# A change to a kernel

A Trainium2 kernel in raw Bass. Each change is traced through the code before it is run; then its result is given, and at the end why.

## The inputs

The reference program's inputs, by name, type and shape:

~~~text
x: float32 [4, 512, 128]
ctx_1024: float32 [4, 154, 128]
mask_SxS2_bk1: bool [512, 154]
mask_BxS2_bf0: bool [4, 154]
L0_attn_W_q: float32 [128, 128]
L0_attn_b_q: float32 [128]
L0_attn_W_k: float32 [128, 128]
L0_attn_b_k: float32 [128]
L0_attn_W_v: float32 [128, 128]
L0_attn_b_v: float32 [128]
L0_attn_W_o: float32 [128, 128]
L0_attn_b_o: float32 [128]
L0_xattn_Wq: float32 [128, 128]
L0_xattn_bq: float32 [128]
L0_xattn_Wk: float32 [128, 128]
L0_xattn_bk: float32 [128]
L0_xattn_Wv: float32 [128, 128]
L0_xattn_bv: float32 [128]
L0_xattn_Wo: float32 [128, 128]
L0_xattn_bo: float32 [128]
L0_ffn_Wg: float32 [8, 128]
L0_ffn_W1: float32 [8, 128, 512]
L0_ffn_b1: float32 [8, 512]
L0_ffn_W2: float32 [8, 512, 128]
L0_ffn_b2: float32 [8, 128]
L1_attn_Wq: float32 [128, 128]
L1_attn_bq: float32 [128]
L1_attn_Wk: float32 [128, 128]
L1_attn_bk: float32 [128]
L1_attn_Wv: float32 [128, 128]
L1_attn_bv: float32 [128]
L1_attn_Wo: float32 [128, 128]
L1_attn_bo: float32 [128]
L1_attn_rel_k: float32 [257, 8]
L1_attn_rel_v: float32 [257, 8]
L1_xattn_Wq: float32 [128, 128]
L1_xattn_bq: float32 [128]
L1_xattn_Wk: float32 [128, 128]
L1_xattn_bk: float32 [128]
L1_xattn_Wv: float32 [128, 128]
L1_xattn_bv: float32 [128]
L1_xattn_Wo: float32 [128, 128]
L1_xattn_bo: float32 [128]
L1_ffn_g1: float32 [128]
L1_ffn_g2: float32 [128]
L1_ffn_wq: float32 [128, 1024]
L1_ffn_wk: float32 [128, 256]
L1_ffn_wv: float32 [128, 256]
L1_ffn_wo: float32 [1024, 128]
L1_ffn_router_w: float32 [128, 8]
L1_ffn_router_b: float32 [8]
L1_ffn_w1: float32 [8, 128, 256]
L1_ffn_w2: float32 [8, 128, 256]
L1_ffn_w3: float32 [8, 256, 128]
~~~

## The kernel

This version passes the check below. Parts that the changes do not touch are left out, as marked.

~~~python
from contextlib import ExitStack
import concourse.bass as bass
from concourse import mybir
ALU = mybir.AluOpType
ACT = mybir.ActivationFunctionType
AX = mybir.AxisListType
F32 = mybir.dt.float32
BF16 = mybir.dt.bfloat16
P = 128
B = 4
S = 512
NT = S // P
# ... lines 13 to 19 left out
GR = P // NG4
# ... lines 21 to 35 left out
HQ, HKV, KD = 16, 4, 64
NG = HQ // HKV
NU = S // DK
# ... lines 39 to 46 left out
COLB = ["A_bq", "B_bq", "B_bk", "D_bq", "D_bk", "E_bq", "E_bk"]
# ... lines 48 to 54 left out
        self.parts = []
# ... lines 56 to 69 left out
def decoder(nc, t, out, last="G"):
# ... lines 71 to 73 left out
    with ctx:
# ... lines 75 to 78 left out
        ps = ctx.enter_context(nc.psum_tensor("ps", [P, 8, 512], F32))
# ... lines 80 to 87 left out
        cpick = sb("cpick", [P, 2, P], BF16)
        cmask = sb("cmask", [P, 2, P], BF16)
# ... lines 90 to 125 left out
        xn = sb("xn", [P, NT, P])
# ... lines 127 to 136 left out
        q_t = sb("q_t", [P, S])
        tmp = sb("tmp", [P, S])
# ... lines 139 to 152 left out
        def cut(n):
            used[0] += n
            assert used[0] <= ARENA, used[0]
            return arena[:, used[0] - n:used[0]]
# ... lines 157 to 164 left out
        SH = [{n: sem(f"s_{n}{i}") for n in ("x", "ctx", "xn", "var", "root", "tr", "xT", "ch", "wo")} for i in range(2)]
        NLN = (3, NX3)
        NNORM = (3, [0, 1, 2, 3][NX3])
        NWO = (2, 1 + (NX3 > 0))
        DH = dict(A=(0, 0), B=(0, 1), C=(0, 2), E=(1, 0), F=(1, 1), G=(1, 2))
        s_aq, s_akv, s_aqr, s_akvr, s_akvp, s_abd, s_aout, s_aao, s_aT, s_aTc = map(sem, (
# ... lines 171 to 173 left out
        XA["B"] = XA["E"] = {n: sem(f"s_x_{n}") for n in (
                "kv", "kt", "vrep", "kbd", "vs", "qp", "qt", "mask", "sc", "top", "mt", "mT", "mTc", "st", "exp", "acc", "sum", "pv", "o")}
# ... lines 176 to 179 left out
        TX = dict(kt=cut(KP), kbd=cut(HG * KP), vs=cut(NPER * P), vrep=cut(NPER * P), bmask=cut(NT * KP // 2),
                  top=cut(NT * H), kcol=cut(NPER), gate=cut(NT), open=cut(NT), r=cut(S), kt4=cut(S), v4=cut(S))
        X_KEEP = used[0]
        TX.update(**{f"pt{z}{g}": cut(S) for z in range(2) for g in range(NG4)})
        X_END = used[0]
        xin = cut(NT * P).rearrange("p (i n) -> p i n", i=NT)
# ... lines 186 to 192 left out
        TA = dict(qf=cut(S), kf=cut(S), v1=cut(NT * AW), bd=cut(AW), den=cut(NT * H), ao=cut(S))
        amask_in, kmask_in = (cut(NT * KS).bitcast(mybir.dt.int32).rearrange("p (t k) -> p t k", k=KS) for _ in range(2))
        causal_in = cut(4 * P).rearrange("p (a n) -> p a n", n=P)
        assert used[0] <= X_END
        used[0] = X_END + NT * P
        TX.update(**{f"acc{g}": cut(S) for g in range(NG4)})
        assert used[0] <= ARENA - E1 * P
        used[0] = X_END + NT * P
        xmask_in = cut(2 * KP).rearrange("p (t k) -> p t k", k=KP)
        selw = cut(NPER * P // 2).bitcast(BF16).rearrange("p (j c) -> p j c", c=P)
        assert used[0] <= ARENA - E1 * P
        def turn(k, b, per=NLN):
            if k == "D":
# ... lines 206 to 212 stand in the diff
            for _ in range(0 if k == "G" and b + 1 < B else FILL[k][0]):
                nc.tensor.matmul(ps[:, FILL[k][1], :].rearrange("p (a n) -> p a n", a=NT), identb[:, :],
                                 identb[:, :].unsqueeze(1).to_broadcast([P, NT, P]), start=True, stop=True)
            for i in range(NT):
                pe.wait_ge(s["xn"], at * NT + i + 1)
                ins = nc.tensor.transpose(ps[:, 0, i * P:(i + 1) * P], src[:, i, :], c["ident"])
            ins.then_inc(s["tr"], 1)
            pe.wait_ge(s["xT"], at + 1)
        def act_transpose(act, b, k):
            ph, at = turn(k, b)
            act.wait_ge(SH[ph]["tr"], at + 1)
            nc.scalar.copy(xnT[:, :], ps[:, 0, :]).then_inc(SH[ph]["xT"], 1)
        def dve_norm(dve, ch, b, k, keep=None, src=x, dst=xn):
            ph, at = turn(k, b, NNORM)
            s = SH[ph]
            landed = []
            for i in range(NT):
                if ch.parts and i % 2 == 0:
                    ch.wait(ch.parts[i // 2])
                landed.append(ch.mark(nc.vector.bn_stats(stats[:, i, :], src[:, i, :])))
            ch.parts = []
# ... lines 234 to 240 left out
            if k == "F":
# ... lines 242 to 244 left out
            dve.wait_ge(s["root"], at + 1)
            ch(nc.vector.reciprocal(rstd[:, 0:n], root[:, 0:n]))
            for i in range(NT):
                ins = nc.vector.tensor_scalar(dst[:, i, :], src[:, i, :], mv[:, i, 0:1], rstd[:, i:i + 1],
                                        ALU.subtract, ALU.mult)
                if keep is None:
                    ins.then_inc(s["xn"], 1)
            if keep is not None:
                keep(ins)
        def act_root(act, b, k, then=None):
            ph, at = turn(k, b, NNORM)
# ... lines 256 to 258 left out
            act.wait_ge(SH[ph]["var"], at + 1)
# ... lines 260 to 263 left out
        def pe_project(pe, b, ph, g, wo):
            for i in range(NT):
                nc.tensor.matmul(ps[:, OB[ph, g], i * P:(i + 1) * P], aoT[:, i * P:(i + 1) * P], wo,
                                 start=False, stop=True, skip_group_check=True).then_inc(SH[ph]["wo"], 1)
        def pe_bias(ph, g, bo):
            nc.tensor.matmul(ps[:, OB[ph, g], :].rearrange("p (i n) -> p i n", i=NT), c["ones"][0:1, :],
                             row[bo][0:1, :].unsqueeze(1).to_broadcast([1, NT, P]), start=True, stop=False,
                             skip_group_check=True)
        def dve_residual(dve, ch, b, ph, g, src=x, dst=x):
            dve.wait_ge(SH[ph]["wo"], b * NWO[ph] * NT + (g + 1) * NT)
# ... lines 274 to 305 left out
                ins = nc.tensor.transpose(ps[:, 1, i * P:(i + 1) * P], TA["ao"][:, i * P:(i + 1) * P], c["ident"])
# ... lines 307 to 309 left out
        def act_A(act, b):
# ... lines 311 to 314 left out
            nc.scalar.activation(q_t[:, :], ps[:, 1, :], ACT.Relu, bias=colb[:, 0:1]).then_inc(s_aqr, 1)
            act.wait_ge(s_aT, b + 1)
            nc.scalar.copy(aoT[:, :], ps[:, 1, :]).then_inc(s_aTc, 1)
        def dve_A(dve, ch, b):
# ... lines 319 to 337 left out
            nc.vector.tensor_tensor(TA["qf"], q_t[:, :], dec_row[:, :], ALU.mult).then_inc(s_abd, 1)
# ... lines 339 to 348 left out
                nc.vector.tensor_tensor(TA["ao"][:, i * P:(i + 1) * P].rearrange("p (h e) -> p h e", h=H),
                                        o[:, i, 0:P].rearrange("p (h e) -> p h e", h=H),
                                        den[:, i, :].unsqueeze(2).to_broadcast([P, H, DK]), ALU.mult).then_inc(s_aao, 1)
# ... lines 352 to 374 left out
        def pe_X(pe, b, k):
# ... lines 376 to 383 left out
            def scores(n):
# ... lines 385 to 388 left out
                for g in range(NG4):
                    rows = slice(GR * g, GR * (g + 1))
                    ins = nc.tensor.matmul(ps[:, bank + g, 0:2 * KP], q_t[rows, i * P:(i + 1) * P],
                                           kbd_h[rows, 2 * hp:2 * hp + 2, :, :], start=True, stop=k0 == KS,
                                           skip_group_check=True, tile_position=(GR * g, 0))
# ... lines 394 to 398 left out
                ins.then_inc(s["sc"], 1)
            def keys(j):
                for g in range(NG4):
                    n = NG4 * j + g
                    if n >= NXP:
                        pe.wait_ge(s["exp"], both(k, b) * NPER * NG4 + n - NXP + 1)
                    rows = slice(GR * g, GR * (g + 1))
                    nc.tensor.matmul(ps[:, n % NXP, :], kbd[rows, j * P:(j + 1) * P], q_t[rows, :], start=True, stop=False,
                                     skip_group_check=True, tile_position=(GR * g, 0))
            def shift(j):
                for g in range(NG4):
                    rows = slice(GR * g, GR * (g + 1))
                    nc.tensor.matmul(ps[:, (NG4 * j + g) % NXP, :], sel[rows, j, :], mT[rows, :], start=False, stop=False,
                                     skip_group_check=True, tile_position=(GR * g, 0))
            def hide(j):
                for g in range(NG4):
# ... lines 415 to 417 left out
                    else:
                        ins = nc.tensor.matmul(o[:, 0:KP], identb[:, :], xmaskT[:, j, :], start=False, stop=True,
                                               skip_group_check=True)
                    ins.then_inc(s["st"], 1)
            def values(j):
                for g in range(NG4):
                    if j < NPER - 1:
                        pe.wait_ge(s["exp"], both(k, b) * NPER * NG4 + NG4 * j + g + 1)
                    cols = slice(GR * g, GR * (g + 1))
                    ins = nc.tensor.matmul(ps[cols, XV, :], vs[:, j, cols], TX[f"pt{j % 2}{g}"],
                                           start=(j == 0), stop=(j == NPER - 1), skip_group_check=True,
                                           tile_position=(0, GR * g))
                ins.then_inc(s["pv"], 1)
            def sums():
                for j in (0, NPER - 1):
                    for g in range(NG4):
                        if j == 0:
                            pe.wait_ge(s["acc"], both(k, b) * NACC + NACC - NG4 + g + 1)
                        else:
                            pe.wait_ge(s["exp"], both(k, b) * NPER * NG4 + NG4 * j + g + 1)
                        ins = nc.tensor.matmul(ps[GR * g:GR * (g + 1), XS, :], vmask[:, j, :],
                                         TX[f"pt{j % 2}{g}"] if j else TX[f"acc{g}"], start=(j == 0), stop=(j == NPER - 1),
                                         skip_group_check=True, tile_position=(0, GR * g))
                ins.then_inc(s["sum"], 1)
# ... lines 442 to 467 left out
            for i in range(NT):
                pe.wait_ge(s["o"], both(k, b) * NT + i + 1)
                nc.tensor.matmul(ps[:, OB[DH[k][0], 1], i * P:(i + 1) * P], aoT[:, i * P:(i + 1) * P], w[k + "_o"],
                                 start=False, stop=True, skip_group_check=True).then_inc(SH[DH[k][0]]["wo"], 1)
# ... lines 472 to 477 left out
        def act_X(act, b, k):
# ... lines 479 to 485 left out
            nc.scalar.activation(q_t[:, :], ps[:, 4, :], ACT.Identity, bias=colb[:, qb:qb + 1]).then_inc(s["qt"], 1)
# ... lines 487 to 490 left out
            nc.scalar.copy(mT[:, :], ps[:, 4, :]).then_inc(s["mTc"], 1)
            if k == "B":
                act.wait_ge(s_flipped, NPER + 5)
            for n in range(NPER * NG4):
                j, g = n // NG4, n % NG4
                if j >= 2:
                    act.wait_ge(s["pv"], both(k, b) * NPER + j - 1)
                    act.wait_ge(s["acc"], both(k, b) * NACC + NG4 * max(j - 3, 0) + g + 1)
                act.wait_ge(s["st"], both(k, b) * NPER * NG4 + n + 1)
                nc.scalar.activation(TX[f"pt{j % 2}{g}"], ps[:, n % NXP, :], ACT.Exp, scale=scale,
                                     bias=kcol[:, b, j:j + 1] if k == "B" else pcol[:, j:j + 1]).then_inc(s["exp"], 1)
# ... lines 502 to 508 left out
        def dve_X(dve, ch, b, k):
# ... lines 510 to 518 left out
            for n in range(NXH):
                i, hp, bank = n // 2, n % 2, 4 * (n % 2)
                dve.wait_ge(s["sc"], both(k, b) * NXH + n + 1)
                nc.vector.tensor_reduce(top_x[:, i, :, 2 * hp:2 * hp + 2],
                                        ps[:, bank:bank + NG4, 0:2 * KP].rearrange("p g (h k) -> p g h k", h=2)[:, :, :, 0:KS],
                                        AX.X, ALU.max).then_inc(s["top"], 1)
# ... lines 525 to 530 left out
            for j in range(1, NPER - 1):
                for g in range(NG4):
                    dve.wait_ge(s["exp"], both(k, b) * NPER * NG4 + NG4 * j + g + 1)
# ... lines 534 to 537 left out
            dve.wait_ge(s["sum"], both(k, b) + 1)
# ... lines 539 to 541 left out
            for i in range(NT):
# ... lines 543 to 545 left out
                if i == 0:
                    dve.wait_ge(s["pv"], both(k, b) * NPER + NPER)
                nc.vector.tensor_tensor(aoT[:, part[i]], ps[:, XV, part[i]], r[:, part[i]], ALU.mult).then_inc(s["o"], 1)
            if k == "B":
                ph = DH[k][0]
                dve.wait_ge(SH[ph]["wo"], b * NWO[ph] * NT + 2 * NT)
# ... lines 552 to 571 left out
        def dve_first(ch, logits, best, oh, done=None, then=None):
# ... lines 573 to 601 left out
        def pe_masks(pe):
            pe.wait_ge(SH[0]["xn"], turn("B", 0)[1] * NT + 1)
# ... lines 604 to 625 left out
        def act_masks(act):
            for j in (0, 2, 4):
                act.wait_ge(s_flip, j + 1)
                nc.scalar.copy(amaskT[:, j, :], ps[:, 2 + j, :]).then_inc(s_flipped, 1)
            act.wait_ge(s_flip, NPER + 1)
            nc.scalar.copy(sel[:, 0:4, :].rearrange("p a n -> p (a n)"), ps[:, 0, :]).then_inc(s_flipped, 1)
# ... lines 632 to 641 left out
        def pool_prepare(pool):
# ... lines 643 to 649 left out
            nc.gpsimd.tensor_copy(cmask[:, :, :], causal_in[:, 2:4, :]).then_inc(s_mask, 1)
        def dve_prepare(dve):
            dve.wait_ge(s_const[1], 16 * len(GROUPS[1]))
            nc.vector.tensor_reduce(pcol[:, :], vmask[:, :, :], AX.X, ALU.max).then_inc(s_prep, 1)
# ... lines 654 to 739 left out
        def act_C(act):
            nc.scalar.activation(warm[:, 18:19], c["ones"][:, 0:1], ACT.Gelu)
            act.wait_ge(SC["table"], 1)
            for s in range(NS):
# ... lines 744 to 747 left out
                for j in range(NC1):
                    nc.scalar.activation(TC[f"h{s % 2}"][:, j * P:(j + 1) * P], ps[:, 2 + s % 2, j * P:(j + 1) * P], ACT.Gelu,
                                         bias=colb[:, bass.ds(e * NC1 + (len(COLB) + j), 1)]).then_inc(SC["hs"], 1)
# ... lines 751 to 772 left out
        def dve_C(dve, ch):
# ... lines 774 to 779 left out
            def copy(s):
                dve.wait_ge(SC["tx"], s + 1)
                if s >= 2:
                    dve.wait_ge(SC["h"], s - 1)
                V.tensor_copy(TC[f"xT{s % 2}"], ps[:, s % 2, 0:P]).then_inc(SC["xt"], 1)
# ... lines 785 to 833 left out
        QD = NU // 2
# ... lines 835 to 848 left out
        nmax = sb("nmax", [P, NU])
        rsum = sb("rsum", [P, 2, NU])
        rinv = sb("rinv", [P, NU])
# ... lines 852 to 876 left out
        def act_D0(act, b):
# ... lines 878 to 886 left out
            nc.scalar.activation(TD0["kt"], ps[:, 2 + 3 * (b % 2), :], ACT.Identity, bias=colb[:, kb:kb + 1]).then_inc(SD["kt"], 1)
# ... lines 888 to 890 left out
        def dve_D0_norm(dve, ch, b):
            dve_C_add(dve, ch, b)
            if b:
                dve.wait_ge(SH[0]["tr"], turn("D", b)[1])
# ... lines 895 to 919 left out
        def sp_D0(sp, b):
            one = lambda a, b: a[b:b + 1].rearrange("o p n -> p (o n)")
            sp.wait_ge(SD["qt"], b * 2 + 2)
            sp.dma_start(one(q_s, b), q_t[:, :]).then_inc(SD["qsp"], 16)
# ... lines 924 to 944 left out
        def sp_D_other(sp, b, g, halves=(0, 1)):
            for z in halves:
                for h in range(4):
                    src = q_s[g:g + 1, (h * B + b) * DK:(h * B + b + 1) * DK, z * S // 2:(z + 1) * S // 2]
                    c0 = (4 * (g ^ z) + h) * QD
                    sp.dma_start((QI if b else QI0)[z * 64:(z + 1) * 64, c0:c0 + QD],
                                 src.rearrange("o d (i u) -> (o i) d u", i=DK)).then_inc(SD["ld"] if b else SDq[g // 2], 16)
        def sp_D_load(sp, b):
            one = lambda a: a[b:b + 1].rearrange("o p n -> p (o n)")
            sp.wait_ge(SD["a"], 5 * b + 1)
            if b >= 2:
                sp.wait_ge(SD["pv"], 4 * NW * (b - 1))
# ... lines 957 to 961 left out
        def sp_D_store(sp, b):
# ... lines 963 to 967 left out
            for c0 in range(2):
                pairs = lambda a, e: a[64:P, :].rearrange("p (g e n) -> p g e n", g=2 * 4, e=2)[:, :, e, :]
                sp.dma_start(pairs(dst, 1 - c0), pairs(Y2N, c0)).then_inc(SD["yst"], 16)
            sp.wait_ge(SD["yst"], 64 * (b + 1))
        def pe_D(pe):
            def scores(Q):
# ... lines 974 to 980 left out
                if Q >= 1:
                    pe.wait_ge(SD["exp"], 4 * Q - 1)
# ... lines 983 to 989 left out
                for par in range(2):
                    for z in range(2):
# ... lines 992 to 995 left out
                        nc.tensor.matmul(ps[:, (4 * Q + j) % 5, k0:k1], AI[b % 2][64 * z:64 * z + 64, par * NW + w, :],
                                         rk[64 * z:64 * z + 64, r0:r0 + k1 - k0], start=False, stop=True,
                                         skip_group_check=True).then_inc(SD["sc"], 1)
            def flip(Q, j):
                k = 4 * Q + j
                pe.wait_ge(SD["exp"], k + 1)
# ... lines 1002 to 1006 left out
            def values(Q):
                b, w = Q // NW, Q % NW
                q0 = 128 * (Q % 2)
                pe.wait_ge(SD["pta"], 2 * Q + 2)
                pe.wait_ge(SD["ptv"], 2 * Q + 2)
                if Q == 0:
                    pe.wait_ge(SD["ldv"], 16)
                    pe.wait_ge(SD["rv"], 2)
                if w == 0 and b >= 1:
                    pe.wait_ge(SD["yn"], 4 * b)
                elif Q % 2 == 0 and Q:
                    pe.wait_ge(SD["oex"], Q)
                for h in range(2):
                    for t in range(NT):
                        for g in range(4):
                            j0, j1 = 2 * h, 2 * h + 1
                            m = PT[:, Q % 2, j0, t * P + GW * (g ^ j0):t * P + GW * (g ^ j0) + 1]
                            step = S + GW * (g ^ j1) - GW * (g ^ j0)
                            nc.tensor.matmul(ps[GW * g:GW * (g + 1), OBK, q0 + 64 * h:q0 + 64 * h + 64],
                                             VT[b % 2][:, t * P + GW * g:t * P + GW * (g + 1)],
                                             bass.AP(m.tensor, m.offset, [list(m.ap[0]), [step, 2], [1, GW]]),
                                             start=(t == 0), stop=(t == NT - 1), skip_group_check=True,
                                             tile_position=(0, GW * g))
                near = [tiles_D(w, z) for z in range(2)]
                n = len(near[0])
                for par in range(2):
                    for t in range(n):
                        for x4 in range(4):
                            z, ih = x4 // 2, x4 % 2
                            j = 2 * par + z
                            u = unit_D(w, j)[0]
                            t0 = z * RVZ + (8 * u + S - P - P * near[z][t] - RV0) * DK + ih * GW
                            ins = nc.tensor.matmul(ps[GW * x4:GW * (x4 + 1), OBK, 256 + q0 + 64 * par:256 + q0 + 64 * par + 64],
                                                   rv[:, t0:t0 + GW],
                                                   PT[:, Q % 2, j, near[z][t] * P:(near[z][t] + 1) * P]
                                                   .rearrange("p (h i) -> p h i", h=H)[:, :, 4 * ih:4 * ih + 4],
                                                   start=(t == 0), stop=(t == n - 1), skip_group_check=True,
                                                   tile_position=(0, GW * x4))
                            if t == n - 1 and par == 1:
                                ins.then_inc(SD["pv"], 1)
# ... lines 1047 to 1058 left out
            def spread_other(b):
                pe.wait_ge(SD["ee"], 2 * b + 2)
                pe.wait_ge(SD["yn"], 4 * b + 1)
                for z in range(2):
                    nc.tensor.matmul(ps[64 * z:64 * z + 64, OBK, :], rmask[:, :], E2R[:, z * S:(z + 1) * S],
                                     start=True, stop=True, skip_group_check=True).then_inc(SD["r"], 1)
# ... lines 1065 to 1083 left out
        def act_D(act):
            def exp(k):
# ... lines 1086 to 1089 left out
                nc.scalar.activation(PB[k % 6], ps[:, k % 5, :], ACT.Exp, bias=nmax[:, u:u + 1],
                                     accum_out=rsum[:, b % 2, u:u + 1]).then_inc(SD["exp"], 1)
            def copy(k):
                Q, j = k // 4, k % 4
                act.wait_ge(SD["t"], k + 1)
                if Q >= 2:
                    act.wait_ge(SD["pv"], 4 * (Q - 1))
                if Q == 0:
                    act.wait_ge(SD["spill"], 48 * B)
                nc.scalar.copy(PT[:, Q % 2, j, :], ps[:, TB[0], :]).then_inc(SD["pta"], 1)
            def shift(b):
                act.wait_ge(SD["yn"], 4 * b + 4)
                nc.scalar.activation(Y2N, Y2N, ACT.Identity, bias=rvcol[:, 0:1]).then_inc(SD["y2"], 1)
# ... lines 1103 to 1118 left out
        def dve_D(dve):
            build_second(dve, 0)
            def top(k):
                dve.wait_ge(SD["sc"], k // 2 * 2 + 2)
                nc.vector.tensor_reduce(nmax[:, k % NU:k % NU + 1], ps[:, k % 5, :], AX.X, ALU.max, negate=True)\
                    .then_inc(SD["max"], 1)
            def copy(k):
                Q, j = k // 4, k % 4
                dve.wait_ge(SD["t"], k + 1)
                if Q >= 2:
                    dve.wait_ge(SD["pv"], 4 * (Q - 1))
                nc.vector.tensor_copy(PT[:, Q % 2, j, :], ps[:, TB[1], :]).then_inc(SD["ptv"], 1)
            def pick(Q):
                dve.wait_ge(SD["pv"], 4 * (Q + 1))
                if Q >= 2:
                    dve.wait_ge(SD["sum"], Q // 2)
# ... lines 1135 to 1141 left out
            def add(Q):
# ... lines 1143 to 1146 left out
                nc.vector.tensor_reduce(yraw.rearrange("p (a n) -> p a n", a=2)[:, :, w2 * 64:w2 * 64 + 64],
                                        picked.rearrange("p (a n h) -> p a n h", a=2, h=4), AX.X, ALU.add)\
                    .then_inc(SD["sum"], 1)
            def invert(b):
                dve.wait_ge(SD["exp"], NU * (b + 1))
                if b >= 1:
                    dve.wait_ge(SD["ee"], 2 * b)
                nc.vector.reciprocal(rinv[:, :], rsum[:, b % 2, :]).then_inc(SD["rin"], 1)
            def own(b):
                dve.wait_ge(SD["r"], 6 * b + 4)
                dve.wait_ge(SD["sum"], NW // 2 * (b + 1))
# ... lines 1158 to 1222 left out
        def pool_D(pool):
            def spread(b):
                pool.wait_ge(SD["ld"], LD * b)
                if b >= 2:
                    pool.wait_ge(SD["sc"], NU * (b - 1))
# ... lines 1228 to 1230 left out
            def expand(b):
# ... lines 1232 to 1234 left out
                nc.gpsimd.tensor_tensor(E1R.rearrange("p (u i) -> p u i", i=DK), rinv[:, :].unsqueeze(2).to_broadcast([P, NU, DK]),
                                        rmask[:, 0:64:DK].unsqueeze(1).to_broadcast([P, NU, DK]), ALU.mult).then_inc(SD["ee"], 1)
                b0 = c["block"][:, 0:1]
                nc.gpsimd.tensor_tensor(E2R.rearrange("p (z u h) -> p z u h", z=2, h=H),
                                        rinv[:, :].rearrange("p (u z) -> p z u", z=2).unsqueeze(3).to_broadcast([P, 2, QD, H]),
# ... lines 1240 to 1249 left out
        def sp_D1(sp, b):
            sp.dma_start(own4[:, b * S:(b + 1) * S], y1_s[b:b + 1].rearrange("o p n -> p (o n)")).then_inc(SD["ao"], 16)
            for g in range(B):
                for h in range(4):
                    src = y2_s[g:g + 1].rearrange("o (z d) (c h n) -> (o d) z c h n", d=DK, c=B, h=4)[:, :, b, h, :]
                    dst = other4[GW * g + DK * h:GW * g + DK * (h + 1), b * S:(b + 1) * S].rearrange("p (z n) -> p z n", n=QD)
                    sp.dma_start(dst, src).then_inc(SD["ao"], 16)
            sp.dma_start(x4[:, b * S:(b + 1) * S], x_s[b:b + 1].rearrange("o p n -> p (o n)")).then_inc(SD["ao"], 16)
            sp.wait_ge(SD["ao"], b * D1 + D1)
        def pe_D1(pe, b):
            pe_X_context(pe, b, "E")
            pe_bias(1, 0, "D_bo")
            pe.wait_ge(SD["at"], b * 2 + 2)
            pe_project(pe, b, 1, 0, w["D_o"])
        def pool_D1(pool, b):
            pool.wait_ge(SD["ao"], b * D1 + D1)
            for z in range(2):
                own = own4[:, bass.ds(b * S, S)].rearrange("p (w r z i) -> p z i r w", w=NW, r=2, z=2)[:, z]
                other = other4[:, bass.ds(b * S, S)].rearrange("p (z i r w) -> p z i r w", z=2, i=DK, r=2)[:, z]
                nc.gpsimd.tensor_tensor(by_unit(aoT, z), own, other, ALU.add).then_inc(SD["at"], 1)
        def dve_D1(dve, ch, b):
            dve_X_values(dve, b, "E")
            dve_residual(dve, ch, b, 1, 0, src=x4[:, bass.ds(b * S, S)].rearrange("p (i n) -> p i n", i=NT))
        SF = {n: sem("s_f_" + n) for n in ("kp", "kr", "vp", "v", "qp", "qm", "qr", "sc", "max", "exp", "nrm", "t",
# ... lines 1274 to 1281 stand in the diff
        NTQ = HQ * KD // P
        HALVES = (slice(0, KD), slice(KD, P))
        FQB = ((0, 1), (2, 3), (5, 6), (4, 7))
# ... lines 1285 to 1294 stand in the diff
            ch(nc.vector.tensor_reduce(mv[:, :, 0], tmp[:, :].rearrange("p (i n) -> p i n", i=NT), AX.X, ALU.add))
            nc.vector.tensor_scalar(var[:, 0:NT], mv[:, :, 0], 1.0 / P, RMS_EPS, ALU.mult, ALU.add).then_inc(s["var"], 1)
            dve.wait_ge(s["root"], b * NNORM[1] + g + 1)
            ch(nc.vector.reciprocal(rstd[:, 0:NT], root[:, 0:NT]))
            for i in range(NT):
                nc.vector.scalar_tensor_tensor(dst[:, i, :], src[:, i, :], rstd[:, i:i + 1], gamma,
                                               ALU.mult, ALU.mult).then_inc(s["xn"], 1)
        def pe_F(pe, b):
            pe_transpose(pe, b, "F", yn)
            for a in range(HKV * KD // P):
                for m in range(2):
                    nc.tensor.matmul(ps[:, FKB[a][m], :], fwk[:, m, a * P:(a + 1) * P], xnT[:, :],
                                     start=True, stop=True).then_inc(SF["kp"], 1)
# ... lines 1308 to 1310 left out
                ins = nc.tensor.matmul(ps[:, 5 + i // 2, i % 2 * 256:i % 2 * 256 + 256], xnT[:, i * P:(i + 1) * P],
                                       fwv[:, :], start=True, stop=True)
            ins.then_inc(SF["vp"], 1)
            def queries(a):
                if a == 1:
                    pe.wait_ge(SF["kr"], b * 2 + 1)
                elif a == 2:
                    pe.wait_ge(SF["v"], b + 1)
                elif a == 3:
                    pe.wait_ge(SF["kr"], b * 2 + 2)
                for m in range(2):
                    if a >= 4:
                        pe.wait_ge(SF["qm"], b * 2 * NTQ + 2 * (a - 4) + m + 1)
# ... lines 1324 to 1392 stand in the diff
            act_transpose(act, b, "F")
# ... lines 1394 to 1431 stand in the diff
            dve_norm(dve, ch, b, "F", ch)
            ch(nc.vector.tensor_tensor(rstd[:, 0:NT], rstd[:, NT:2 * NT], root[:, 0:NT], ALU.mult))
            for i in range(NT):
                nc.vector.scalar_tensor_tensor(yn[:, i, :], xn[:, i, :], rstd[:, i:i + 1], row["F_g1"],
                                               ALU.mult, ALU.mult).then_inc(SH[1]["xn"], 1)
            if b:
                dve_G_slot(dve, ch, b - 1)
            for a in range(HKV * KD // P):
                dve.wait_ge(SF["kp"], b * 4 + 2 * a + 2)
                nc.vector.tensor_tensor(TF["t%d" % a], ps[:, FKB[a][0], :], rot[:, 2, :], ALU.mult)
                ch(nc.vector.tensor_tensor(TF["u%d" % a], ps[:, FKB[a][1], :], rot[:, 3, :], ALU.mult))
                nc.vector.tensor_tensor(TF["kr%d" % a], TF["t%d" % a], TF["u%d" % a], ALU.add).then_inc(SF["kr"], 1)
            def rotate(a):
                if a >= 2:
                    dve.wait_ge(SF["qr"], b * NTQ + a - 1)
                else:
                    dve.wait_ge(SF["kr"], b * 2 + a + 1)
                for m in range(2):
                    dve.wait_ge(SF["qp"], b * 2 * NTQ + 2 * a + m + 1)
# ... lines 1451 to 1468 stand in the diff
            top(0, 1)
            norm(0, 0)
# ... lines 1471 to 1487 stand in the diff
                nc.gpsimd.tensor_tensor(TF["q%d" % a], TF["t%d" % (a % 2)], TF["u%d" % (a % 2)], ALU.add)\
                    .then_inc(SF["qr"], 1)
        SG = {n: sem("s_g_" + n) for n in ("gate", "d", "e2", "oh", "cum", "seen", "pick", "rank", "slot", "count", "table", "a", "p", "zero", "idx", "pad")}
        SG_out = [sem("s_g_out%d" % i) for i in range(4)]
        ld_c, st_c = ([len(range(z, NS, n)) for z in range(n)] for n in (NXB, 4))
        NC2 = HID2 // P
        used[0] = 0
        GW4 = 2 * P + 2
        G4 = cw[:, 0:NTT * GW4].rearrange("p (t n) -> p t n", n=GW4)
        XBG = [cut(GW4) for _ in range(NXB)]
        g_p = sb("g_p", [P, 1])
        pad8 = sb("g_pad", [P, E2], mybir.dt.int32)
# ... lines 1500 to 1502 left out
        TG = dict(**{f"xT{z}": cut(P) for z in range(2)}, **{f"w{z}": cut(2 * HID2) for z in range(3)},
                  **{n + str(z): cut(HID2) for n in "aph" for z in range(2)}, **{f"y{z}": cut(P) for z in range(4)})
        TG.update(oh=sb("g_oh", [P, NT * 2 * E2])[:, :], cum=sb("g_cum", [P, NT * 2 * E2])[:, :], sum=sb("g_sum", [P, 2 * E2])[:, :])
        yn4, xo4 = (lambda b, k=k: G4[:, b * NT:(b + 1) * NT, k * P:(k + 1) * P] for k in range(2))
        cy4 = lambda b: G4[:, b * NT:(b + 1) * NT, 2 * P]
        gw12 = late[:, sum(LATE[:4]):sum(LATE[:6])].rearrange("p (m e n) -> p m e n", m=2, e=E2)
        CE = 2 * E2
        def pe_G_gate(pe, b):
            pe_transpose(pe, b, "G", yn4(b))
# ... lines 1512 to 1515 left out
        def act_G_gate(act, b):
            act_root(act, b, "G")
            if b + 1 < B:
                act_X_keys(act, b + 1, "E")
            act_transpose(act, b, "G")
        def act_G_second(act, b):
            act.wait_ge(SG["d"], b + 1)
            nc.scalar.activation(gs["e2"][:, :], gs["t1"][:, :], ACT.Exp).then_inc(SG["e2"], 1)
        def dve_G_gate(dve, ch, b):
            V = nc.vector
            dve_rms(dve, ch, b, 2, xn[:, :, :], yn4(b), row["F_g2"])
            ch(V.tensor_tensor(xo4(b), x[:, :, :], xn[:, :, :], ALU.add))
# ... lines 1528 to 1538 left out
        def pe_G_count(pe, b):
# ... lines 1540 to 1544 left out
            nc.tensor.matmul(cum.rearrange("p (i n) -> p i n", i=NT), c["ones"],
                             ohsum[:, :].unsqueeze(1).to_broadcast([P, NT, CE]), start=False, stop=False,
                             skip_group_check=True)
# ... lines 1548 to 1567 left out
            V.tensor_reduce(TG["sum"], TG["oh"].rearrange("p (i n) -> p n i", i=NT), AX.X, ALU.add)
            ch(V.tensor_tensor(junk, cum[:, :, 0, :], cum[:, :, 1, :], ALU.add))
            V.tensor_tensor(ohsum[:, :], ohsum[:, :], TG["sum"], ALU.add)
# ... lines 1571 to 1660 left out
        def act_G(act):
            nc.scalar.activation(warm[:, 19:20], c["ones"][:, 0:1], ACT.Gelu)
            def linear(s):
# ... lines 1664 to 1666 left out
                nc.scalar.copy(TG[f"a{s % 2}"], ps[:, 3 + 2 * (s % 2), 0:HID2]).then_inc(SG["a"], 1)
# ... lines 1668 to 1686 left out
        def dve_G(dve, ch):
# ... lines 1688 to 1691 left out
            def copy(s):
                dve.wait_ge(SC["tx"], NS + s + 1)
                if s >= 2:
                    dve.wait_ge(SC["h"], NS + s - 1)
                V.tensor_copy(TG[f"xT{s % 2}"], ps[:, s % 2, 0:P]).then_inc(SC["xt"], 1)
# ... lines 1697 to 1771 left out
        def _(sp):
# ... lines 1773 to 1777 left out
            def load_group(names, landed):
                for name in names:
# ... lines 1780 to 1792 left out
                    sp.dma_start(dst[tuple(slice(None) for _ in dst.shape)], src).then_inc(landed, 16)
# ... lines 1794 to 1803 left out
            for b in range(B - 1):
                sp.wait_ge(SH[0]["xn"], (b * NLN[0] + DH["B"][1]) * NT + 1)
# ... lines 1806 to 1822 left out
            for b in range(B - 1):
                sp.wait_ge(XA["E"]["kv"], (B + b) * 2 + 2)
# ... lines 1825 to 1877 left out
        def _(dve):
# ... lines 1879 to 1907 left out
            nc.vector.tensor_reduce(rvcol[:, 0:1], rvd, AX.X, ALU.add).then_inc(s_prep, 1)
# ... lines 1909 to 1964 left out
def arrays_of(inputs):
# ... lines 1966 to 1992 left out
    vec.update(F_g1=g["L1_ffn_g1"], F_g2=g["L1_ffn_g2"], G_rb=rb, rank=(E1 - r).astype(f), index=r.astype(f))
# ... lines 1994 to 1998 left out
    for j in range(NPER):
        at = j * P + r
# ... lines 2001 to 2060 left out
~~~

## The check

Each version is built for the chip and then run in the instruction-level simulator with its race detector on. The run must end, and the outputs must be finite and agree with the reference within bounds. A version can fail by a data race, a semaphore race, a deadlock, NaN or inf, wrong values, a read of memory that it has not written, or a refusal by the build. The simulator fills memory that was never written with NaN and refuses most reads of bytes that still belong to an earlier tile.

## Change 1, to the kernel above

~~~diff
--- before.py
+++ after.py
@@ -206,7 +206,7 @@
                 return 0, B * per[0] + b
             ph, g = DH[k]
             return ph, b * per[ph] + g
-        FILL = dict(A=(8, 0), B=(14, 0), C=(14, 0), D=(14, 0), E=(14, 6), F=(24, 0), G=(14, 0))
+        FILL = dict(A=(8, 0), B=(14, 0), C=(14, 0), D=(14, 0), E=(14, 6), F=(24, 0), G=(14, 1))
         def pe_transpose(pe, b, k, src=xn):
             ph, at = turn(k, b)
             s = SH[ph]
@@ -1274,8 +1274,8 @@
                                            "ptc", "pv", "ao", "wo")}
         used[0] = 0
         TF = dict(t0=cut(S), t1=cut(S), u0=cut(S), u1=cut(S), v=cut(NT * HKV * KD), kr0=cut(S), kr1=cut(S),
-                  nmax=cut(4), rsum=cut(4), rinv=cut(4), p0=cut(2 * S), p1=cut(2 * S),
-                  **{f"q{i}": cut(S) for i in range(HQ * KD // P)}, ao0=q_t[:, :], ao1=tmp[:, :])
+                  nmax=cut(8), rsum=cut(8), rinv=cut(8), p0=cut(2 * S), p1=cut(2 * S),
+                  **{f"q{i}": cut(S) for i in range(HQ * KD // P)})
         assert used[0] <= ARENA - S
         PTF = [[TF[n + str(h)] for h in range(2)] for n in "tu"]
         yn = arena[:, ARENA - S:ARENA].rearrange("p (i n) -> p i n", i=NT)
@@ -1285,10 +1285,19 @@
         FKB = ((2, 3), (4, 7))
         FSB = ((0, 1), (2, 3))
         FTB = (5, 6)
-        IORDER = (3, 0, 2, 1)
-        NUF = NTQ * NT
-        def unit(n):
-            return n // NT, IORDER[n % NT]
+        FOB = (4, 7)
+        FWB = 0
+        PAIR = (((0, 3),), ((0, 0), (0, 2)), ((0, 1), (1, 1)), ((1, 0), (1, 2)), ((1, 3),))
+        NPR = len(PAIR)
+        NGF = NTQ // 2 * NPR
+        def parts(n):
+            at, out = 0, []
+            for z, i in PAIR[n % NPR]:
+                out.append((n // NPR * 2 + z, i, at, at + (i + 1) * P))
+                at += (i + 1) * P
+            return out
+        def groups_of(a):
+            return a // 2 * NPR + (3 if a % 2 == 0 else 5)
         def dve_rms(dve, ch, b, g, src, dst, gamma):
             s = SH[1]
             ch(nc.vector.tensor_tensor(tmp[:, :].rearrange("p (i n) -> p i n", i=NT), src, src, ALU.mult))
@@ -1324,69 +1333,70 @@
                     nc.tensor.matmul(ps[:, FQB[a % 4][m], :], fwq[:, m, a * P:(a + 1) * P], xnT[:, :],
                                      start=True, stop=True).then_inc(SF["qp"], 1)
             def scores(n):
-                a, i = unit(n)
-                wd = (i + 1) * P
                 if n < 2:
                     pe.wait_ge(SF["qm"], b * 2 * NTQ + 2 * (4 + n) + 2)
-                if n % NT == 0:
+                for a, i, c0, c1 in parts(n):
                     pe.wait_ge(SF["qr"], b * NTQ + a + 1)
-                for h in range(2):
-                    nc.tensor.matmul(ps[:, FSB[n % 2][h], 0:wd], TF["q%d" % a][HALVES[h], i * P:(i + 1) * P],
-                                     TF["kr%d" % (a % 2)][HALVES[h], 0:wd], start=True, stop=False, skip_group_check=True)
-                for z in range(2):
                     for h in range(2):
-                        ins = nc.tensor.matmul(ps[:, FSB[n % 2][h], i * P + z * KD:wd], cpick[HALVES[h], z, :],
-                                               cmask[HALVES[h], z, z * KD:P], start=False, stop=(z == 1), skip_group_check=True)
-                        if z == 1:
-                            ins.then_inc(SF["sc"], 1)
+                        nc.tensor.matmul(ps[:, FSB[n % 2][h], c0:c1], TF["q%d" % a][HALVES[h], i * P:(i + 1) * P],
+                                         TF["kr%d" % (a % 2)][HALVES[h], 0:c1 - c0], start=(c0 == 0), stop=False, skip_group_check=True)
+                for a, i, c0, c1 in parts(n):
+                    for z in range(2):
+                        for h in range(2):
+                            ins = nc.tensor.matmul(ps[:, FSB[n % 2][h], c1 - P + z * KD:c1], cpick[HALVES[h], z, :],
+                                                   cmask[HALVES[h], z, z * KD:P], start=False, stop=(z == 1), skip_group_check=True)
+                            if z == 1 and c1 == S:
+                                ins.then_inc(SF["sc"], 1)
             def flip(n):
-                i = unit(n)[1]
                 if n == 0:
                     pe.wait_ge(SF["qm"], b * 2 * NTQ + 2 * 6 + 2)
                 for h in range(2):
-                    pe.wait_ge(SF["nrm"], b * 2 * NUF + 2 * n + h + 1)
+                    pe.wait_ge(SF["nrm"], b * 2 * NGF + 2 * n + h + 1)
                     if n >= 1:
-                        pe.wait_ge(SF["ptc"], b * 2 * NUF + 2 * (n - 1) + h + 1)
-                    for j in range(i + 1):
+                        pe.wait_ge(SF["ptc"], b * 2 * NGF + 2 * (n - 1) + h + 1)
+                    for j in range(NT):
                         ins = nc.tensor.transpose(ps[:, FTB[h], j * P:(j + 1) * P],
                                                   TF["p%d" % (n % 2)][:, h * S + j * P:h * S + (j + 1) * P], c["ident"])
                     ins.then_inc(SF["t"], 1)
             def values(n):
-                a, i = unit(n)
-                pe.wait_ge(SF["ptc"], b * 2 * NUF + 2 * n + 2)
+                pe.wait_ge(SF["ptc"], b * 2 * NGF + 2 * n + 2)
                 if n == 0:
                     pe.wait_ge(SF["qm"], b * 2 * NTQ + 2 * NTQ)
-                elif n % NT == 0:
-                    pe.wait_ge(SF["ao"], b * NTQ + a)
-                for j in range(i + 1):
-                    for h in range(2):
-                        v0 = j * HKV * KD + (2 * a + h) % HKV * KD
-                        ins = nc.tensor.matmul(ps[HALVES[h], 4, i * P:(i + 1) * P], TF["v"][:, v0:v0 + KD],
-                                               PTF[n % 2][h][:, j * P:(j + 1) * P], start=(j == 0), stop=(j == i),
-                                               skip_group_check=True)
-                        if j == i:
-                            ins.then_inc(SF["pv"], 1)
+                for a, i, c0, c1 in parts(n):
+                    if a >= 2:
+                        pe.wait_ge(SF["ao"], b * NTQ + a - 1)
+                    for j in range(i + 1):
+                        for h in range(2):
+                            v0 = j * HKV * KD + (2 * a + h) % HKV * KD
+                            ins = nc.tensor.matmul(ps[HALVES[h], FOB[a % 2], i * P:(i + 1) * P], TF["v"][:, v0:v0 + KD],
+                                                   PTF[n % 2][h][:, c0 + j * P:c0 + (j + 1) * P], start=(j == 0), stop=(j == i),
+                                                   skip_group_check=True)
+                            if j == i and c1 == S:
+                                ins.then_inc(SF["pv"], 1)
             def project(a):
                 pe.wait_ge(SF["ao"], b * NTQ + a + 1)
                 for i in range(NT):
-                    ins = nc.tensor.matmul(ps[:, 7, i * P:(i + 1) * P], TF["ao%d" % (a % 2)][:, i * P:(i + 1) * P],
+                    ins = nc.tensor.matmul(ps[:, FWB, i * P:(i + 1) * P], TF["q%d" % a][:, i * P:(i + 1) * P],
                                            fwo[:, a, :], start=(a == 0 and i == 0), stop=(a == NTQ - 1),
                                            skip_group_check=True)
-                ins.then_inc(SF["wo"], 1)
+                if a == NTQ - 1:
+                    ins.then_inc(SF["wo"], 1)
             for a in range(NTQ):
                 queries(a)
             for n in range(2):
                 scores(n)
-            for n in range(NUF):
-                a, r = n // NT, n % NT
+            for n in range(NGF):
                 flip(n)
-                if n + 2 < NUF:
+                if n + 2 < NGF:
                     scores(n + 2)
                 if n >= 1:
                     values(n - 1)
-                if r == 2 and a >= 1:
-                    project(a - 1)
-            values(NUF - 1)
+                if n == NGF - 2:
+                    for a in range(NTQ // 2):
+                        project(a)
+            for a in range(NTQ // 2, NTQ - 1):
+                project(a)
+            values(NGF - 1)
             project(NTQ - 1)
         def act_F(act, b):
             act_root(act, b, "F", then=ACT.Exp)
@@ -1394,38 +1404,36 @@
             act.wait_ge(SF["vp"], b + 1)
             nc.scalar.copy(TF["v"], ps[:, 5:7, :].rearrange("p a n -> p (a n)")).then_inc(SF["v"], 1)
             def exp(n, h):
-                wd = (unit(n)[1] + 1) * P
-                k4 = n % 2 * 2 + h
-                act.wait_ge(SF["max"], b * 2 * NUF + 2 * n + h + 1)
+                act.wait_ge(SF["max"], b * 2 * NGF + 2 * n + h + 1)
                 if n >= 2:
-                    act.wait_ge(SF["t"], b * 2 * NUF + 2 * (n - 2) + h + 1)
-                nc.scalar.activation(TF["p%d" % (n % 2)][:, h * S:h * S + wd], ps[:, FSB[n % 2][h], 0:wd], ACT.Exp,
-                                     bias=TF["nmax"][:, k4:k4 + 1],
-                                     accum_out=TF["rsum"][:, k4:k4 + 1]).then_inc(SF["exp"], 1)
+                    act.wait_ge(SF["t"], b * 2 * NGF + 2 * (n - 2) + h + 1)
+                for k, (a, i, c0, c1) in enumerate(parts(n)):
+                    k8 = n % 2 * 4 + h * 2 + k
+                    ins = nc.scalar.activation(TF["p%d" % (n % 2)][:, h * S + c0:h * S + c1], ps[:, FSB[n % 2][h], c0:c1], ACT.Exp,
+                                               bias=TF["nmax"][:, k8:k8 + 1], accum_out=TF["rsum"][:, k8:k8 + 1])
+                ins.then_inc(SF["exp"], 1)
             def copy(n, h):
-                wd = (unit(n)[1] + 1) * P
-                act.wait_ge(SF["t"], b * 2 * NUF + 2 * n + h + 1)
+                act.wait_ge(SF["t"], b * 2 * NGF + 2 * n + h + 1)
                 if n == 0 and h == 0:
                     act.wait_ge(SF["qr"], b * NTQ + NTQ)
                 if n >= 2:
-                    act.wait_ge(SF["pv"], b * 2 * NUF + 2 * (n - 1))
-                nc.scalar.copy(PTF[n % 2][h][:, 0:wd], ps[:, FTB[h], 0:wd]).then_inc(SF["ptc"], 1)
+                    act.wait_ge(SF["pv"], b * 2 * NGF + 2 * (n - 1))
+                nc.scalar.copy(PTF[n % 2][h], ps[:, FTB[h], :]).then_inc(SF["ptc"], 1)
             def gather(a):
-                act.wait_ge(SF["pv"], b * 2 * NUF + (a + 1) * 2 * NT)
-                if a >= 2:
-                    act.wait_ge(SF["wo"], b * NTQ + a - 1)
-                nc.scalar.copy(TF["ao%d" % (a % 2)], ps[:, 4, :]).then_inc(SF["ao"], 1)
+                act.wait_ge(SF["pv"], b * 2 * NGF + 2 * groups_of(a))
+                nc.scalar.copy(TF["q%d" % a], ps[:, FOB[a % 2], :]).then_inc(SF["ao"], 1)
             exp(0, 0)
             exp(0, 1)
             exp(1, 0)
-            for n in range(NUF):
-                if n + 1 < NUF:
+            for n in range(NGF):
+                if n + 1 < NGF:
                     exp(n + 1, 1)
                 copy(n, 0)
                 copy(n, 1)
-                if n % NT == 0 and n:
-                    gather(n // NT - 1)
-                if n + 2 < NUF:
+                for a in range(NTQ - 1):
+                    if n == groups_of(a):
+                        gather(a)
+                if n + 2 < NGF:
                     exp(n + 2, 0)
             gather(NTQ - 1)
         def dve_F(dve, ch, b):
@@ -1451,18 +1459,20 @@
                     nc.vector.tensor_tensor(TF["tu"[m] + str(a % 2)], ps[:, FQB[a % 4][m], :], rot[:, m, :], ALU.mult)\
                         .then_inc(SF["qm"], 1)
             def top(n, h):
-                wd = (unit(n)[1] + 1) * P
-                k4 = n % 2 * 2 + h
-                dve.wait_ge(SF["sc"], b * 2 * NUF + 2 * n + h + 1)
-                nc.vector.tensor_reduce(TF["nmax"][:, k4:k4 + 1], ps[:, FSB[n % 2][h], 0:wd], AX.X, ALU.max, negate=True)\
-                    .then_inc(SF["max"], 1)
+                dve.wait_ge(SF["sc"], b * 2 * NGF + 2 * n + h + 1)
+                for k, (a, i, c0, c1) in enumerate(parts(n)):
+                    k8 = n % 2 * 4 + h * 2 + k
+                    ins = nc.vector.tensor_reduce(TF["nmax"][:, k8:k8 + 1], ps[:, FSB[n % 2][h], c0:c1], AX.X, ALU.max, negate=True)
+                ins.then_inc(SF["max"], 1)
             def norm(n, h):
-                wd = (unit(n)[1] + 1) * P
-                k4 = slice(n % 2 * 2 + h, n % 2 * 2 + h + 1)
-                dve.wait_ge(SF["exp"], b * 2 * NUF + 2 * n + h + 1)
-                ch(nc.vector.reciprocal(TF["rinv"][:, k4], TF["rsum"][:, k4]))
-                nc.vector.tensor_scalar(TF["p%d" % (n % 2)][:, h * S:h * S + wd], TF["p%d" % (n % 2)][:, h * S:h * S + wd],
-                                        TF["rinv"][:, k4], None, ALU.mult).then_inc(SF["nrm"], 1)
+                k8 = n % 2 * 4 + h * 2
+                both8 = slice(k8, k8 + len(parts(n)))
+                p = TF["p%d" % (n % 2)][:, h * S:(h + 1) * S]
+                dve.wait_ge(SF["exp"], b * 2 * NGF + 2 * n + h + 1)
+                ch(nc.vector.reciprocal(TF["rinv"][:, both8], TF["rsum"][:, both8]))
+                for k, (a, i, c0, c1) in enumerate(parts(n)):
+                    ins = nc.vector.tensor_scalar(p[:, c0:c1], p[:, c0:c1], TF["rinv"][:, k8 + k:k8 + k + 1], None, ALU.mult)
+                ins.then_inc(SF["nrm"], 1)
             for a in range(NTQ):
                 rotate(a)
             top(0, 0)
@@ -1471,17 +1481,17 @@
             top(1, 0)
             norm(0, 1)
             top(1, 1)
-            for n in range(NUF):
-                if n + 1 < NUF:
+            for n in range(NGF):
+                if n + 1 < NGF:
                     norm(n + 1, 0)
-                if n + 2 < NUF:
+                if n + 2 < NGF:
                     top(n + 2, 0)
-                if n + 1 < NUF:
+                if n + 1 < NGF:
                     norm(n + 1, 1)
-                if n + 2 < NUF:
+                if n + 2 < NGF:
                     top(n + 2, 1)
-            dve.wait_ge(SF["wo"], b * NTQ + NTQ)
-            ch(nc.vector.tensor_tensor(xn[:, :, :], ps[:, 7, :].rearrange("p (i n) -> p i n", i=NT), xn[:, :, :], ALU.add))
+            dve.wait_ge(SF["wo"], b + 1)
+            ch(nc.vector.tensor_tensor(xn[:, :, :], ps[:, FWB, :].rearrange("p (i n) -> p i n", i=NT), xn[:, :, :], ALU.add))
         def pool_F(pool, b):
             for a in range(NTQ):
                 pool.wait_ge(SF["qm"], b * 2 * NTQ + 2 * a + 2)
~~~

### Trace

**Step 1. The hunks in order.**
- `FILL`: G's filler matmuls move from PSUM bank 0 to bank 1.
- `TF`: `nmax`, `rsum` and `rinv` grow from 4 to 8 columns. `ao0`/`ao1` (over `q_t`, `tmp`) go.
- Constants: `FOB=(4,7)`, `FWB=0`, `PAIR`, `NGF`, `parts` and `groups_of` replace `IORDER`, `NUF` and `unit`.
- `pe_F`: `scores`, `flip` and `values` run per group. `project` reads `q{a}` and writes bank 0. `wo` is incremented once per batch.
- `act_F`: `exp` runs per part, `copy` is full width, `gather` writes `q{a}` from bank 4 or 7.
- `dve_F`: `top` and `norm` run per part. The final wait is `b + 1`, and the read is from bank 0.

**Step 2. Shapes.** NTQ = 16*64/128 = 8, NPR = 5, NGF = 20. Part ranges:
- n=0: (a0,i3) 0:512.
- n=1: (a0,i0) 0:128 and (a0,i2) 128:512.
- n=2: (a0,i1) 0:256 and (a1,i1) 256:512.
- n=3: (a1,i0) 0:128 and (a1,i2) 128:512.
- n=4: (a1,i3) 0:512.

Each a gets i = 0..3 once, and every group ends at 512. Group 19 is (a7,i3). `groups_of` gives 3,5,8,10,13,15,18,20, one past the last group of each a.

**Step 3. Written-bits in `scores`.** Does the second part's `start=False` add onto stale data? The first part has `start=(c0 == 0)`. The Trainium skill's PSUM page says such a matmul clears the bits of the whole 2 KiB bank over the quadrants written, so columns 128:512 are overwritten, then the masks add. All part scores precede all masks. The two halves are different row tiles but go to different banks, `FSB[n % 2][h]`. Columns `c1 - P + z * KD:c1` match `cmask[..., z * KD:P]` in width. `sc` rises when `z == 1 and c1 == S`, twice a group, h=0 on its final write. `top` waits 2n+h+1, which matches.

**Step 4. nmax, rsum, rinv.** k8 = n%2*4 + h*2 + k reaches 7, inside 8. Can `top(n+2)` overwrite an `nmax` still in use? It waits for `sc` of n+2, issued after `flip(n)`, which waits `nrm` of n, after `exp(n)`. Ordered. `exp(n)` waits `t` of n-2, hence `nrm`, before rewriting `rsum` and `p`. The first of two ops carries no increment. ACT and DVE queues are strict FIFO, and the passing `rotate`-style pair (`t%d` without an increment, `u%d` with `ch`, then an add reading both) relies on the later completion covering the earlier. For ACT the page gives FIFO but no explicit completion rule; a small doubt remains. Both operands of the per-part reciprocal are the same width, and each scalar is [P,1].

**Step 5. flip and copy.** All four blocks of `p` are written since the parts cover 512 columns, so no unwritten block is transposed. `flip(0)` waits qm 2*6+2 = 14, freeing banks 5 and 6. Later flips wait `ptc` of n-1. `values` reads block `c0 + j * P`, where key block j of that part lies. `copy(n)` waits pv 2(n-1), so values(n-2) has released `PTF[n % 2]`.

**Step 6. values and gather.** Bank 4 holds even a, bank 7 odd a. `values(0)` waits qm 16, so the query read of banks 4 and 7 is over. values(2) writes (a0,i1) to bank 4 and (a1,i1) to bank 7. pv gains 2 per group. `gather(0)` at ACT n=3 waits pv 6, from values(2) at PE n=3, which needs only ptc 6. It reads bank 4 while values(3) writes bank 7: no collision. values(5) (a=2) waits ao 1; values(7) (a=3) waits ao 2, given by `gather(1)` at ACT n=5, which waits pv 10 from PE n=5. Both producers are earlier. Middle trip: values(12) at PE n=13 needs ao 4 from `gather(3)` at ACT n=10. Starting another i clears bits, not finished data; h=0 and h=1 use different partitions.

**Step 7. q{a} as output.** `gather(a)` overwrites `q{a}` after pv of a's last group, and its scores precede those values in PE order. PE completes matmuls in program order by the tensor page. q7 is overwritten after pv 40. For the next batch, Pool writes `q0` after new `qm` counts, which DVE produces after its `wo` wait; `project` is finished by then.

**Step 8. Bank 0 for project.** It is also `FSB[0][0]`. Are even-group scores still alive? `project(0..3)` runs at n = 18, after `flip(18)` waited both `nrm` counts, hence both exps of group 18. The remaining group 19 uses banks 2 and 3. Only `a == 0 and i == 0` starts, clearing the bank; the others overwrite then add. This closes inside `pe_F`.

**Step 9. The tail.** ACT at n=18 does `gather(6)` with pv 36, from values(17) at PE n=18. PE then runs flip(19), values(18), project 4,5,6 (ao 7), values(19), project(7) (ao 8). `gather(7)` waits pv 40 from values(19), which precedes project(7). ACT copy(19) waits t of flip(19) and pv 36. No cycle. `wo` becomes b+1 and `dve.wait_ge(SF["wo"], b + 1)` agrees.

**Step 10. After F.** Bank 0 must survive until DVE reads it. G's transposes write bank 0 but wait `s["xn"]`, which `dve_rms` raises after the read. The 14 fillers for b=3 would have cleared bank 0 unguarded; they now go to bank 1, last read by exp(18,1), already waited. For b<3 there are no fillers, but `act_G_gate` does `act_X_keys(act, b + 1, "E")` before its transpose copy, so PE must issue the E keys before G's transpose, perhaps right after F. Their banks and position are in omitted lines; this is not settled.

**Step 11. Space and names.** The arena grows 12 fp32 words, 48 bytes; ARENA is not shown. Other uses of `ao0`, `SF["wo"]` or `NUF` are not in the printed lines. `q_t` and `tmp` merely lose a user.

**Step 12. Weighing.** Printed counts, banks and lifetimes agree. The riskiest access is the held result in bank 0; its visible threats close with `G=(14, 1)` and the `xn` wait, leaving the hidden E-key banks. A pass is forecast, with a PSUM data race as the leading alternative.

Verdict before the run: it passes the check (chance of passing: 76 in 100).

### Result

The version passed the check. It also gave the right result on a Trainium2 chip.

## Why change 1 passed

A near version failed with a data race:

~~~text
PsumBankConflict: PSUM bank conflict (core 0): Activation READ(ps) and the earlier DVE READ(ps) both use PSUM bank 2, partitions 0-31, and nothing orders them: the earlier instruction is DVE instruction #1252 and engine Activation is only synchronized with DVE instructions through #1251.
Prior Instruction I-23973 : DVE TensorReduce out=[dt.float32@arena_set+4101:[[12000, 128], [1, 1]]] in=[dt.float32@ps_set+1152:[[4096, 128], [1, 384]]] op=AluOpType.max axis=AxisListType.X negate=True  update:S[s_f_max]++1
[cut]
~~~

From that version to this one:

~~~diff
--- before.py
+++ after.py
@@ -207,5 +207,5 @@
             ph, g = DH[k]
             return ph, b * per[ph] + g
-        FILL = dict(A=(8, 0), B=(14, 0), C=(14, 0), D=(14, 0), E=(14, 6), F=(24, 0), G=(14, 0))
+        FILL = dict(A=(8, 0), B=(14, 0), C=(14, 0), D=(14, 0), E=(14, 6), F=(24, 0), G=(14, 1))
         def pe_transpose(pe, b, k, src=xn):
             ph, at = turn(k, b)
@@ -1297,6 +1297,4 @@
                 at += (i + 1) * P
             return out
-        def tops(b, n):
-            return 2 * (b * NTQ * NT + n // NPR * 2 * NT + sum(map(len, PAIR[:n % NPR])))
         def groups_of(a):
             return a // 2 * NPR + (3 if a % 2 == 0 else 5)
@@ -1407,9 +1405,9 @@
             nc.scalar.copy(TF["v"], ps[:, 5:7, :].rearrange("p a n -> p (a n)")).then_inc(SF["v"], 1)
             def exp(n, h):
+                act.wait_ge(SF["max"], b * 2 * NGF + 2 * n + h + 1)
                 if n >= 2:
                     act.wait_ge(SF["t"], b * 2 * NGF + 2 * (n - 2) + h + 1)
                 for k, (a, i, c0, c1) in enumerate(parts(n)):
                     k8 = n % 2 * 4 + h * 2 + k
-                    act.wait_ge(SF["max"], tops(b, n) + h * len(parts(n)) + k + 1)
                     ins = nc.scalar.activation(TF["p%d" % (n % 2)][:, h * S + c0:h * S + c1], ps[:, FSB[n % 2][h], c0:c1], ACT.Exp,
                                                bias=TF["nmax"][:, k8:k8 + 1], accum_out=TF["rsum"][:, k8:k8 + 1])
@@ -1465,6 +1463,6 @@
                 for k, (a, i, c0, c1) in enumerate(parts(n)):
                     k8 = n % 2 * 4 + h * 2 + k
-                    nc.vector.tensor_reduce(TF["nmax"][:, k8:k8 + 1], ps[:, FSB[n % 2][h], c0:c1], AX.X, ALU.max, negate=True)\
-                        .then_inc(SF["max"], 1)
+                    ins = nc.vector.tensor_reduce(TF["nmax"][:, k8:k8 + 1], ps[:, FSB[n % 2][h], c0:c1], AX.X, ALU.max, negate=True)
+                ins.then_inc(SF["max"], 1)
             def norm(n, h):
                 k8 = n % 2 * 4 + h * 2
~~~

The easiest place to break was a group with two parts, where both parts of one half `h` share a score bank. Groups 1, 2 and 3 of each five have two parts. DVE reduces `c0:c1` part by part and ACT then reads the same bank in `exp`. `ins.then_inc(SF["max"], 1)` stands after the part loop, and `act.wait_ge(SF["max"], b * 2 * NGF + 2 * n + h + 1)` stands before all of `exp`. ACT therefore enters the bank only after DVE's last reduce.

The near version incremented `max` at each reduce and waited per part with `tops(b, n) + h * len(parts(n)) + k + 1`. ACT could start part 0 while DVE read part 1.

The message fits. Input offset 1152 is bank 2, column 128, and 384 columns end at 512. Output `arena_set+4101` is `nmax` column 5, so n is odd, h=0, k=1. ACT was ordered only through #1251, likely the part 0 reduce.

Disjoint columns and read against read do not help. The message applies the rule per bank and partitions, and the Trainium skill's PSUM page says two engines on one bank and quadrant collide, reads included. The near version is not run on a chip in what is printed. The diff also moves G's fillers from bank 0 to bank 1. The message does not concern them, and no printed run isolates them.

The trace in hindsight. The forecast was right. No step tested the near fault. Step 3 matched the `sc` counts, and step 4 noted "The first of two ops carries no increment". Neither said that this late increment keeps ACT out of a bank DVE still reads. Steps 6, 8 and 9 soundly close the output banks, bank 0 and the tail: recounted, `gather(0)` needs pv 6, `gather(6)` 36 and `gather(7)` 40.

Step 4 is false in "per-part reciprocal": one reciprocal over `both8` serves all parts of a half.

Step 12's "riskiest access", bank 0, is not the place where the near version failed. Step 10 rested on left-out lines for the E keys, and step 11 for `ARENA`. The pass settles both for the check, and the chip run gave the right result. Step 4's ACT completion doubt drew no objection.

To carry over. When one PSUM bank is split by columns into parts, on the same partitions, that one engine reduces and another then reads, and nothing else orders them, check that the reader waits for the last part's reduce in that bank, not for its own part's. Disjoint columns and read-only access do not prevent the conflict.
